# A change to a kernel

A Trainium2 kernel in raw Bass. Each change is traced through the code before it is run; then its result is given, and at the end why.

## The inputs

From the reference program:

~~~python
kernel_name = 'mk_dlrm_tower_d1_rec_r8_1ddd2b'
~~~

The reference program's inputs, by name, type and shape:

~~~text
dense_ctx: float32 [512, 16]
ids: int32 [512, 39]
tbl_0: float32 [1000, 16]
tbl_1: float32 [1250, 16]
tbl_2: float32 [1250, 16]
tbl_3: float32 [12500, 16]
tbl_4: float32 [125000, 16]
tbl_5: float32 [12500, 16]
tbl_6: float32 [1250, 16]
tbl_7: float32 [125000, 16]
tbl_8: float32 [1250, 16]
tbl_9: float32 [12500, 16]
tbl_10: float32 [1000, 16]
tbl_11: float32 [12500, 16]
tbl_12: float32 [1250, 16]
tbl_13: float32 [12500, 16]
tbl_14: float32 [1250, 16]
tbl_15: float32 [12500, 16]
tbl_16: float32 [125000, 16]
tbl_17: float32 [12500, 16]
tbl_18: float32 [125000, 16]
tbl_19: float32 [12500, 16]
tbl_20: float32 [125000, 16]
tbl_21: float32 [1000, 16]
tbl_22: float32 [12500, 16]
tbl_23: float32 [12500, 16]
tbl_24: float32 [1250, 16]
tbl_25: float32 [1000, 16]
tbl_26: float32 [125000, 16]
tbl_27: float32 [1250, 16]
tbl_28: float32 [125000, 16]
tbl_29: float32 [12500, 16]
tbl_30: float32 [1000, 16]
tbl_31: float32 [1250, 16]
tbl_32: float32 [1000, 16]
tbl_33: float32 [1250, 16]
tbl_34: float32 [125000, 16]
tbl_35: float32 [1000, 16]
tbl_36: float32 [1000, 16]
tbl_37: float32 [1250, 16]
tbl_38: float32 [1250, 16]
W_top1: float32 [400, 512]
b_top1: float32 [512]
W_top2: float32 [512, 256]
b_top2: float32 [256]
W_top3: float32 [256, 1]
L0_rec_f0: float32 [1521, 128]
L0_rec_f1: float32 [4992, 128]
L0_rec_f2: float32 [4992, 128]
~~~

## The kernel

This version passes the check below.

~~~python
import concourse.bass as bass
from concourse import mybir
from contextlib import ExitStack
F0, D, MAPS = 39, 16, 128
B, CB, SB = 512, 32, 8
CHUNKS = B // CB
COLS = CB * D
SUBS = CB // SB
BT, PER_BT = 128, 128 // CB
PAIR, PAIRS = 2 * CB, B // (2 * CB)
PARTS = 3
FH, XH = (F0 + 1) // 2, 64
SHIFTS = (F0 + 1) // 2
T0 = (SHIFTS + 2) // 3
T0_ROWS = [min(3, SHIFTS - 3 * t) * F0 for t in range(T0)]
FG = (F0 + 3) // 4
FG_ROWS = [32 * min(4, F0 - 4 * i) for i in range(FG)]
GG = MAPS // 32
HALVES = 2 * FG
RING = 4
H1, H2 = 512, 256
POOL_LO = [(0, 1, 3, 4, 6, 7, 9, 10, 12, 13, 15, 16, 18, 19), (1, 3, 5, 8, 10, 12, 14, 16, 18),
           (0, 1, 3, 4, 6, 7, 9, 10, 12, 13, 15, 16, 18, 19), (1, 3, 5, 8, 10, 12, 14, 16, 18)]
GATHER_STEPS = 24
AHEAD_Z, AHEAD_POOL, AHEAD_DVE = 3, 2, 1
PAIR_AT = (0, 1, 3, 4, 5, 7, 8)
X1_AT = (1, 3, 4, 5, 7, 8, 9)
TURN_AT, TURNED_AT, S_AT, S_COPY_AT = ([base + 2 * s for s in range(SUBS)] for base in (1, 2, 3, 4))
OUT2_AT, H1_AT, H2_AT, Y_AT = (11, 12, 13), 15, 17, 19
SPLIT_AT = (5, 6, 7, 8)
X0_TURN_AT = (10, 12)
SEL_A = 0
SEL_B = SEL_A + 3 * F0
SEL_F = SEL_B + T0 * 3 * F0
SEL_3 = SEL_F + FG * 128
IDB = SEL_3 + F0 + 1
SEL_COLS = IDB + 128
def dlrm_tower(nc, dense_t, ids, first_rows, tables, w0a, w0b, w1, w2, wt1, wt1d, wt2, wt3, bt1, bt2, sel, eye_mask, y):
    fp32, bf16, f32r, i32 = mybir.dt.float32, mybir.dt.bfloat16, mybir.dt.float32r, mybir.dt.int32
    ALU, ACT, AX = mybir.AluOpType, mybir.ActivationFunctionType, mybir.AxisListType
    with ExitStack() as ctx:
        def sb(name, shape, dt=fp32):
            return ctx.enter_context(nc.sbuf_tensor(name, shape, dt))
        def bank(name):
            return ctx.enter_context(nc.psum_tensor(name, [128, 512], fp32))
        def sem(name):
            return ctx.enter_context(nc.semaphore(name))
        sel_sb = sb("sel_sb", [128, SEL_COLS], bf16)
        sel_a = sel_sb[:, SEL_A:SEL_A + 3 * F0]
        eye_sb = sb("eye_sb", [128, 128 + SB])
        eye = eye_sb[:, 0:128]
        mask = eye_sb[:, 128:128 + SB]
        w0_sb = sb("w0_sb", [3 * F0, T0, MAPS])
        w1_hi = sb("w1_hi", [128, FG * GG, MAPS], f32r)
        w1_lo = sb("w1_lo", [128, FG * GG, MAPS], f32r)
        w2_sb = sb("w2_sb", [128, F0, MAPS])
        wt1_sb = sb("wt1_sb", [128, 3, H1])
        wt1d_sb = sb("wt1d_sb", [D, H1])
        wt2_sb = sb("wt2_sb", [128, H1 // 128, H2])
        wt3_sb = sb("wt3_sb", [128, H2 // 128])
        bt1_sb = sb("bt1_sb", [128, H1 // 128])
        bt2_sb = sb("bt2_sb", [128, H2 // 128])
        dense_sb = sb("dense_sb", [D, B])
        ids_sb = sb("ids_sb", [128, PAIRS, FH], i32)
        first_rows_sb = sb("first_rows_sb", [128, 1, FH], i32)
        ids_now = sb("ids_now", [128, 1, FH], i32)
        e_sb = sb("e_sb", [128, FH, D])
        e_rest = sb("e_rest", [128, D, FH])
        e_parts = sb("e_parts", [128, D, XH], bf16)
        x0t = sb("x0t", [128, 4, COLS], bf16)
        a_sb = sb("a_sb", [3 * F0, COLS])
        z0_sb = sb("z0_sb", [3 * F0, COLS])
        x1_sb = sb("x1_sb", [128, 2, COLS])
        x1_rep = sb("x1_rep", [128, 2, GG, COLS])
        z_sb = sb("z_sb", [128, RING, 2, COLS])
        z_hi = sb("z_hi", [128, RING, 2, COLS], f32r)
        z_lo = sb("z_lo", [128, RING, 2, COLS], f32r)
        x2_sb = sb("x2_sb", [128, COLS])
        x2t_sb = sb("x2t_sb", [128, 2, 128 + F0 + 1])
        diag_sb = sb("diag_sb", [128, 2, SB, F0 + 1])
        s_sb = sb("s_sb", [128, FG * GG, BT])
        out0 = sb("out0", [128, BT])
        out2 = sb("out2", [128, BT])
        h1_sb = sb("h1_sb", [128, H1 // 128, BT])
        h2_sb = sb("h2_sb", [128, H2 // 128, BT])
        y_sb = sb("y_sb", [1, B])
        w0_raw = z_sb[0:3 * F0, :, :, :].rearrange("p r j c -> p (r j c)")
        w0a_raw = w0_raw[:, 0:T0 * MAPS].rearrange("p (t m) -> p t m", t=T0)
        w0b_raw = w0_raw[:, T0 * MAPS:2 * T0 * MAPS].rearrange("p (t m) -> p t m", t=T0)
        rep_ps = [bank("rep_ps0"), bank("rep_ps1")]
        pair_ps = bank("pair_ps")
        x1_ps = bank("x1_ps")
        x2_ps = [bank("x2_ps0"), bank("x2_ps1")]
        turn_ps = bank("turn_ps")
        s_ps = bank("s_ps")
        first_banks = [pair_ps, s_ps, x2_ps[0], x2_ps[1]]
        consts_in = sem("consts_in")
        ids_in = sem("ids_in")
        w0_in = sem("w0_in")
        w1_in = sem("w1_in")
        late_in = sem("late_in")
        ids_moved = sem("ids_moved")
        e_in = sem("e_in")
        e_step = sem("e_step")
        e_split = sem("e_split")
        turned = sem("turned")
        x0t_ready = sem("x0t_ready")
        w0_ready = sem("w0_ready")
        w1_hi_ready = sem("w1_hi_ready")
        w1_lo_ready = sem("w1_lo_ready")
        pads_ready = sem("pads_ready")
        a_done = sem("a_done")
        a_ready = sem("a_ready")
        pair_done = sem("pair_done")
        z0_ready = sem("z0_ready")
        x1_done = sem("x1_done")
        x1_ready = sem("x1_ready")
        x1_spread = [[sem(f"x1_spread{p}{jp}") for jp in range(2)] for p in range(2)]
        rep_done = sem("rep_done")
        z_ready = sem("z_ready")
        z_hi_ready = sem("z_hi_ready")
        z_lo_pool = sem("z_lo_pool")
        z_lo_dve = sem("z_lo_dve")
        l1_done = sem("l1_done")
        x2_ready = sem("x2_ready")
        sum0_done = sem("sum0_done")
        x2t_done = sem("x2t_done")
        x2t_ready = sem("x2t_ready")
        diag_ready = sem("diag_ready")
        s_done = sem("s_done")
        s_ready = sem("s_ready")
        out2_done = sem("out2_done")
        out2_ready = sem("out2_ready")
        h1_done = sem("h1_done")
        h1_ready = sem("h1_ready")
        h2_done = sem("h2_done")
        h2_ready = sem("h2_ready")
        y_done = sem("y_done")
        y_ready = sem("y_ready")
        y_stored = sem("y_stored")
        def on_pool(n):
            return n % HALVES in POOL_LO[n // HALVES % PER_BT]
        per_tile = {pool_has: sum(on_pool(n) == pool_has for n in range(HALVES * PER_BT)) for pool_has in (True, False)}
        def wait_z_lo(eng, t, n):
            mine = on_pool(n)
            whole = n // (HALVES * PER_BT)
            count = per_tile[mine] * whole + sum(on_pool(i) == mine for i in range(n - whole * HALVES * PER_BT + 1))
            eng.wait_ge(z_lo_pool if mine else z_lo_dve, per_tile[mine] * t + count)
        LATE = 8
        SPREADS = 16 * 2 * 4
        def exists(t, k):
            return not isinstance(t, int) or 0 <= 4 * t + k < CHUNKS
        def slots(eng, one, first=None):
            one(0, -2)
            if first:
                first()
            one(0, -1)
            one(0, 0)
            with eng.Fori(0, B // BT - 1) as t:
                for k in range(1, PER_BT + 1):
                    one(t, k)
            for k in range(1, PER_BT + 1):
                one(B // BT - 1, k)
        block = ctx.enter_context(nc.Block())
        @block.sync
        def _(sp):
            sp.dma_start(sel_sb[:, :], sel.bitcast(bf16)).then_inc(consts_in, 16)
            sp.dma_start(eye_sb[:, :], eye_mask).then_inc(consts_in, 16)
            sp.dma_start(w0a_raw, w0a).then_inc(w0_in, 16)
            sp.dma_start(w0b_raw, w0b).then_inc(w0_in, 16)
            sp.dma_start(s_sb[:, :, :], w1).then_inc(w1_in, 16)
            sp.dma_start(w2_sb[:, :, :], w2).then_inc(late_in, 16)
            sp.dma_start(wt1_sb[:, :, :], wt1).then_inc(late_in, 16)
            sp.dma_start(wt1d_sb[:, :], wt1d).then_inc(late_in, 16)
            sp.dma_start(wt2_sb[:, :, :], wt2).then_inc(late_in, 16)
            sp.dma_start(wt3_sb[:, :], wt3).then_inc(late_in, 16)
            sp.dma_start(bt1_sb[:, :], bt1).then_inc(late_in, 16)
            sp.dma_start(bt2_sb[:, :], bt2).then_inc(late_in, 16)
            sp.dma_start(dense_sb[:, :], dense_t).then_inc(late_in, 16)
            def slot(t, k):
                n = k + 1
                if exists(t, n):
                    sp.wait_ge(x1_ready, 4 * t + n + 1)
                    for j in range(GG):
                        for r in range(4):
                            sp.dma_start(x1_rep[32 * r:32 * r + 32, n % 2, j, :],
                                         x1_sb[32 * j:32 * j + 32, n % 2, :]).then_inc(x1_spread[n % 2][j // 2], 16)
            slots(sp, slot)
            sp.wait_ge(y_ready, B // BT)
            sp.dma_start(y, y_sb[:, :]).then_inc(y_stored, 16)
            sp.wait_ge(y_stored, 16)
        @block.gpsimd
        def _(pool):
            pool.dma_start(ids_sb[:, :, :], ids).then_inc(ids_in, 16)
            pool.dma_start(first_rows_sb[:, :, :], first_rows).then_inc(ids_in, 16)
            nc.gpsimd.memset(e_sb[:, FH - 1, :], 0.0).then_inc(pads_ready, 1)
            nc.gpsimd.memset(e_parts[:, :, PARTS * FH:], 0.0).then_inc(pads_ready, 1)
            for half in range(2):
                nc.gpsimd.memset(x2t_sb[:, half, 128 + F0:], 1.0).then_inc(pads_ready, 1)
            pool.wait_ge(ids_in, 32)
            def gather(pair, step):
                if step == 0:
                    if not isinstance(pair, int) or pair > 0:
                        pool.wait_ge(e_split, pair)
                    nc.gpsimd.tensor_tensor(ids_now[:, :, :], ids_sb[:, bass.ds(pair, 1), :],
                                            first_rows_sb[:, :, :], ALU.add).then_inc(ids_moved, 1)
                    return
                for i in range(FH * (step - 1) // (GATHER_STEPS - 1), FH * step // (GATHER_STEPS - 1)):
                    rows = 128 if FH + i < F0 else XH
                    pool.indirect_dma_start(
                        out=e_sb[0:rows, i, :], out_offset=None, in_=tables,
                        in_offset=bass.IndirectOffsetOnAxis(ap=ids_now[0:rows, 0, i:i + 1], axis=0)).then_inc(e_in, 16)
            gather(0, 0)
            pool.wait_ge(pads_ready, 4)
            pool.wait_ge(ids_moved, 1)
            for step in range(1, GATHER_STEPS):
                gather(0, step)
            def slot(t, k):
                for h in range(HALVES):
                    if k % 2 == 1 and h == 1 and exists(t, k + 3):
                        pool.wait_ge(ids_moved, 2 * t + (k + 3) // 2 + 1)
                    if h in S_AT and exists(t, k - 1):
                        s = S_AT.index(h)
                        pool.wait_ge(x2t_ready, SUBS * 4 * t + SUBS * (k - 1) + s + 1)
                        nc.gpsimd.tensor_tensor(
                            diag_sb[:, s % 2, :, :],
                            x2t_sb[:, s % 2, 128:].rearrange("p (a f) -> p a f", a=1).broadcast_to([128, SB, F0 + 1]),
                            mask.rearrange("p (b a) -> p b a", a=1).broadcast_to([128, SB, F0 + 1]),
                            ALU.mult).then_inc(diag_ready, 1)
                    n = HALVES * k + h + AHEAD_POOL
                    if exists(t, k + (h + AHEAD_POOL) // HALVES) and on_pool(n):
                        pool.wait_ge(z_hi_ready, HALVES * 4 * t + n + 1)
                        if not isinstance(t, int) or HALVES * 4 * t + n >= RING:
                            pool.wait_ge(l1_done, HALVES * 4 * t + n + 1 - RING)
                        nc.gpsimd.tensor_tensor(z_lo[:, n % RING, :, :], z_sb[:, n % RING, :, :],
                                                z_hi[:, n % RING, :, :].bitcast(fp32),
                                                ALU.subtract).then_inc(z_lo_pool, 1)
                    if k % 2 == 1 and exists(t, k + 3):
                        gather(2 * t + (k + 3) // 2, h)
                    if k % 2 == 0 and k > -2 and h < GATHER_STEPS - HALVES and exists(t, k + 2):
                        gather(2 * t + (k + 2) // 2, HALVES + h)
            slots(pool, slot)
        @block.scalar
        def _(act):
            act.wait_ge(w1_in, 16)
            nc.scalar.activation(w1_hi[:, :, :], s_sb[:, :, :], ACT.Copy).then_inc(w1_hi_ready, 1)
            def slot(t, k):
                for h in range(HALVES):
                    if h == 0 and exists(t, k - 1):
                        act.wait_ge(l1_done, HALVES * 4 * t + HALVES * k)
                        nc.scalar.activation(x2_sb[:, :], x2_ps[(k - 1) % 2][:, :], ACT.Copy).then_inc(x2_ready, 1)
                    if h in TURNED_AT and exists(t, k - 1):
                        s = TURNED_AT.index(h)
                        act.wait_ge(x2t_done, SUBS * 4 * t + SUBS * (k - 1) + s + 1)
                        nc.scalar.activation(x2t_sb[:, s % 2, 0:128 + F0], turn_ps[:, 0:128 + F0], ACT.Copy)\
                            .then_inc(x2t_ready, 1)
                    if h in S_COPY_AT and exists(t, k - 1):
                        s = S_COPY_AT.index(h)
                        act.wait_ge(s_done, SUBS * 4 * t + SUBS * (k - 1) + s + 1)
                        at = (k - 1) % PER_BT * CB + s * SB
                        nc.scalar.activation(s_sb[:, 0:F0 + 1, at:at + SB].rearrange("p f b -> p b f"),
                                             s_ps[:, 0:SB * (F0 + 1)].rearrange("p (b f) -> p b f", b=SB),
                                             ACT.Copy).then_inc(s_ready, 1)
                    if h == X1_AT[-1] and exists(t, k + 1):
                        act.wait_ge(x1_done, 4 * t + k + 2)
                        if not isinstance(t, int) or 4 * t + k + 1 >= 2:
                            for jp in range(2):
                                act.wait_ge(x1_spread[(k + 1) % 2][jp], SPREADS * (2 * t) + SPREADS * ((k + 1) // 2))
                            act.wait_ge(sum0_done, 4 * t + k)
                        nc.scalar.activation(x1_sb[:, (k + 1) % 2, :], x1_ps[:, :], ACT.Copy).then_inc(x1_ready, 1)
                    if k % 2 == 0 and h - 1 in X0_TURN_AT and exists(t, k + 2):
                        part = X0_TURN_AT.index(h - 1)
                        act.wait_ge(turned, 4 * t + k + 2 + part + 1)
                        for q in range(2):
                            last = nc.scalar.activation(
                                x0t[:, (k + 2 + q) % 4, :].rearrange("p (s d b) -> p d s b", s=SUBS, d=D)
                                [:, D // 2 * part:D // 2 * (part + 1), :, :],
                                turn_ps[:, :].rearrange("p (d q s b) -> p d q s b", d=D // 2, q=2, s=SUBS)
                                [:, :, q, :, :], ACT.Copy)
                        last.then_inc(x0t_ready, 1)
                    if h == 19 and exists(t, k + 2):
                        act.wait_ge(a_done, 4 * t + k + 3)
                        nc.scalar.activation(a_sb[:, :], pair_ps[0:3 * F0, :], ACT.Copy).then_inc(a_ready, 1)
                    if k == PER_BT and h == OUT2_AT[-1] + 1:
                        act.wait_ge(out2_done, t + 1)
                        nc.scalar.activation(out2[:, :], s_ps[:, 0:BT], ACT.Copy).then_inc(out2_ready, 1)
                    if k == PER_BT and h == H1_AT + 1:
                        act.wait_ge(late_in, 16 * LATE)
                        act.wait_ge(h1_done, t + 1)
                        for m in range(H1 // 128):
                            last = nc.scalar.activation(h1_sb[:, m, :], turn_ps[:, m * BT:(m + 1) * BT], ACT.Relu,
                                                        bias=bt1_sb[:, m:m + 1])
                        last.then_inc(h1_ready, 1)
                    if k == PER_BT and h == H2_AT + 1:
                        act.wait_ge(h2_done, t + 1)
                        for m in range(H2 // 128):
                            last = nc.scalar.activation(h2_sb[:, m, :], s_ps[:, m * BT:(m + 1) * BT], ACT.Relu,
                                                        bias=bt2_sb[:, m:m + 1])
                        last.then_inc(h2_ready, 1)
                    n = HALVES * k + h + AHEAD_Z
                    if exists(t, k + (h + AHEAD_Z) // HALVES):
                        act.wait_ge(z_ready, HALVES * 4 * t + n + 1)
                        if not isinstance(t, int) or HALVES * 4 * t + n >= RING:
                            act.wait_ge(l1_done, HALVES * 4 * t + n + 1 - RING)
                        nc.scalar.activation(z_hi[:, n % RING, :, :], z_sb[:, n % RING, :, :],
                                             ACT.Copy).then_inc(z_hi_ready, 1)
                if k == PER_BT:
                    act.wait_ge(y_done, t + 1)
                    row = t * BT if isinstance(t, int) else act.snap(t * BT)
                    nc.scalar.activation(y_sb[:, bass.ds(row, BT)], turn_ps[0:1, 0:BT], ACT.Copy).then_inc(y_ready, 1)
            slots(act, slot)
        @block.vector
        def _(dve):
            dve.wait_ge(w0_in, 32)
            nc.vector.tensor_tensor(w0_sb[:, :, :], w0a_raw, w0b_raw, ALU.add).then_inc(w0_ready, 1)
            dve.wait_ge(w1_hi_ready, 1)
            nc.vector.tensor_tensor(w1_lo[:, :, :], s_sb[:, :, :], w1_hi[:, :, :].bitcast(fp32),
                                    ALU.subtract).then_inc(w1_lo_ready, 1)
            e_df = e_sb[:, :, :].rearrange("p f d -> p d f")
            def split(pair, step):
                def part(i):
                    return e_parts[:, :, FH * i:FH * (i + 1)]
                if step == 0:
                    dve.wait_ge(e_in, 16 * FH * pair + 16 * FH)
                    if not isinstance(pair, int) or pair > 0:
                        dve.wait_ge(turned, 2 * pair)
                    nc.vector.tensor_copy(part(0), e_df).then_inc(e_step, 1)
                    dve.wait_ge(e_step, 3 * pair + 1)
                if step == 1:
                    nc.vector.tensor_tensor(e_rest[:, :, :], e_df, part(0), ALU.subtract).then_inc(e_step, 1)
                    dve.wait_ge(e_step, 3 * pair + 2)
                if step == 2:
                    nc.vector.tensor_copy(part(1), e_rest[:, :, :]).then_inc(e_step, 1)
                    dve.wait_ge(e_step, 3 * pair + 3)
                if step == 3:
                    nc.vector.tensor_tensor(part(2), e_rest[:, :, :], part(1), ALU.subtract).then_inc(e_split, 1)
            dve.wait_ge(pads_ready, 4)
            for step in range(4):
                split(0, step)
            def slot(t, k):
                for h in range(HALVES):
                    if exists(t, k + (h + AHEAD_Z) // HALVES):
                        n = HALVES * k + h + AHEAD_Z
                        i, jp = n % HALVES // 2, n % 2
                        dve.wait_ge(rep_done, FG * 4 * t + n // 2 + 1)
                        if n % HALVES < 2:
                            at = k + 1
                            dve.wait_ge(x1_spread[at % 2][jp], SPREADS * (2 * t) + SPREADS * (at // 2 + 1))
                        if not isinstance(t, int) or HALVES * 4 * t + n >= RING:
                            dve.wait_ge(z_hi_ready, HALVES * 4 * t + n + 1 - RING)
                            wait_z_lo(dve, t, n - RING)
                        nc.vector.tensor_tensor(
                            z_sb[:, n % RING, :, :],
                            rep_ps[n // 2 % 2][:, :].rearrange("p (a c) -> p a c", a=1).broadcast_to([128, 2, COLS]),
                            x1_rep[:, n // HALVES % 2, 2 * jp:2 * jp + 2, :],
                            ALU.mult).then_inc(z_ready, 1)
                    if h in PAIR_AT and k != -1 and exists(t, k + 1):
                        i = PAIR_AT.index(h)
                        rows = T0_ROWS[i]
                        dve.wait_ge(pair_done, T0 * 4 * t + T0 * (k + 1) + i + 1)
                        nc.vector.tensor_tensor(z0_sb[0:rows, :], pair_ps[0:rows, :], a_sb[0:rows, :],
                                                ALU.mult).then_inc(z0_ready, 1)
                    n = HALVES * k + h + AHEAD_DVE
                    if exists(t, k + (h + AHEAD_DVE) // HALVES) and not on_pool(n):
                        dve.wait_ge(z_hi_ready, HALVES * 4 * t + n + 1)
                        if not isinstance(t, int) or HALVES * 4 * t + n >= RING:
                            dve.wait_ge(l1_done, HALVES * 4 * t + n + 1 - RING)
                        nc.vector.tensor_tensor(z_lo[:, n % RING, :, :], z_sb[:, n % RING, :, :],
                                                z_hi[:, n % RING, :, :].bitcast(fp32),
                                                ALU.subtract).then_inc(z_lo_dve, 1)
                    if h == 3 and exists(t, k - 1):
                        at = (k - 1) % PER_BT * CB
                        dve.wait_ge(x1_ready, 4 * t + k)
                        nc.vector.tensor_reduce(
                            out0[:, at:at + CB].rearrange("p (s b) -> p s b", s=SUBS),
                            x1_sb[:, (k - 1) % 2, :].rearrange("p (s d b) -> p s b d", s=SUBS, d=D),
                            axis=AX.X, op=ALU.add).then_inc(sum0_done, 1)
                    if k % 2 == 0 and k > -2 and h in SPLIT_AT and exists(t, k + 2):
                        split(2 * t + (k + 2) // 2, SPLIT_AT.index(h))
            def first_pairs():
                dve.wait_ge(w0_ready, 1)
                dve.wait_ge(a_ready, 1)
                for i, rows in enumerate(T0_ROWS):
                    dve.wait_ge(pair_done, i + 1)
                    nc.vector.tensor_tensor(z_sb[0:rows, i // 2, i % 2, :], first_banks[i % 4][0:rows, :],
                                            a_sb[0:rows, :], ALU.mult).then_inc(z0_ready, 1)
            slots(dve, slot, first_pairs)
        @block.tensor
        def _(pe):
            pe.wait_ge(consts_in, 32)
            def slot(t, k):
                for h in range(HALVES):
                    i = h // 2
                    turns_x0 = k % 2 == 0 and h in X0_TURN_AT and exists(t, k + 2)
                    if turns_x0 and h == X0_TURN_AT[0]:
                        pe.wait_ge(e_split, 2 * t + (k + 2) // 2 + 1)
                        if exists(t, k - 1):
                            pe.wait_ge(x2t_ready, SUBS * 4 * t + SUBS * k)
                    if turns_x0 and h == X0_TURN_AT[1]:
                        pe.wait_ge(x0t_ready, 4 * t + k + 3)
                    if h % 2 == 0 and exists(t, k + (i + 2) // FG):
                        g = FG * k + i + 2
                        at = (k + (i + 2) // FG) % 4
                        f = (i + 2) % FG
                        if g % FG == 0:
                            pe.wait_ge(x0t_ready, 4 * t + 2 * ((k + 1) // 2 + 1))
                        if not isinstance(t, int) or FG * 4 * t + g >= 2:
                            pe.wait_ge(z_ready, HALVES * 4 * t + 2 * (g - 1))
                        nc.tensor.matmul(rep_ps[g % 2][:, :], sel_sb[:, SEL_F + 128 * f:SEL_F + 128 * (f + 1)],
                                         x0t[:, at, :], start=True, stop=True).then_inc(rep_done, 1)
                    if h in X1_AT and k != -1 and exists(t, k + 1):
                        q = X1_AT.index(h)
                        rows = T0_ROWS[q]
                        pe.wait_ge(z0_ready, T0 * 4 * t + T0 * (k + 1) + q + 1)
                        if q == 0:
                            pe.wait_ge(x1_ready, 4 * t + k + 1)
                        mm = nc.tensor.matmul(x1_ps[:, :], w0_sb[0:rows, q, :], z0_sb[0:rows, :],
                                              start=(q == 0), stop=(q == T0 - 1))
                        if q == T0 - 1:
                            mm.then_inc(x1_done, 1)
                    if h in PAIR_AT and k != -1 and exists(t, k + 1):
                        q = PAIR_AT.index(h)
                        rows = T0_ROWS[q]
                        if q == 0:
                            pe.wait_ge(a_ready, 4 * t + k + 2)
                        nc.tensor.matmul(pair_ps[0:rows, :],
                                         sel_sb[:, SEL_B + 3 * F0 * q:SEL_B + 3 * F0 * q + rows],
                                         x0t[:, (k + 1) % 4, :], start=True, stop=True).then_inc(pair_done, 1)
                    if h in TURN_AT and exists(t, k - 1):
                        s = TURN_AT.index(h)
                        if s == 0:
                            pe.wait_ge(x2_ready, 4 * t + k)
                            pairs = 2 * t + (k + 1) // 2 + 1
                            pe.wait_ge(x0t_ready, 2 * (pairs if not isinstance(t, int) else min(pairs, PAIRS)))
                        else:
                            pe.wait_ge(x2t_ready, SUBS * 4 * t + SUBS * (k - 1) + s)
                        nc.tensor.transpose(turn_ps[:, 0:128], x2_sb[:, 128 * s:128 * s + 128], eye)
                        nc.tensor.matmul(turn_ps[:, 128:128 + F0], x0t[:, (k - 1) % 4, 128 * s:128 * s + 128],
                                         sel_sb[:, SEL_3:SEL_3 + F0], start=True, stop=True).then_inc(x2t_done, 1)
                    if turns_x0:
                        part = X0_TURN_AT.index(h)
                        for d in range(D // 2):
                            for half in range(2):
                                rows = slice(XH * half, XH * (half + 1))
                                mm = nc.tensor.matmul(turn_ps[rows, PAIR * d:PAIR * (d + 1)],
                                                      e_parts[rows, D // 2 * part + d, :],
                                                      sel_sb[rows, IDB + XH * half:IDB + XH * half + PAIR],
                                                      start=True, stop=True)
                        mm.then_inc(turned, 1)
                    if h == 19 and exists(t, k + 2):
                        pe.wait_ge(x0t_ready, 4 * t + 2 * ((k + 2) // 2 + 1))
                        nc.tensor.matmul(pair_ps[0:3 * F0, :], sel_a, x0t[:, (k + 2) % 4, :],
                                         start=True, stop=True).then_inc(a_done, 1)
                    if k == PER_BT and h in OUT2_AT:
                        q = OUT2_AT.index(h)
                        if q == 0:
                            pe.wait_ge(late_in, 16 * LATE)
                            pe.wait_ge(s_ready, SUBS * 4 * t + SUBS * PER_BT)
                        for f in range(F0 * q // len(OUT2_AT), F0 * (q + 1) // len(OUT2_AT)):
                            mm = nc.tensor.matmul(s_ps[:, 0:BT], w2_sb[:, f, :], s_sb[:, f, :],
                                                  start=(f == 0), stop=(f == F0 - 1))
                        if f == F0 - 1:
                            mm.then_inc(out2_done, 1)
                    if k == PER_BT and h == H1_AT:
                        pe.wait_ge(out2_ready, t + 1)
                        pe.wait_ge(sum0_done, 4 * t + 4)
                        if exists(t, k + 2):
                            pe.wait_ge(x0t_ready, 4 * t + k + 4)
                        for m in range(H1 // 128):
                            cols = slice(m * 128, (m + 1) * 128)
                            to = turn_ps[:, m * BT:(m + 1) * BT]
                            nc.tensor.matmul(to, wt1_sb[:, 0, cols], out0[:, :], start=True, stop=False)
                            nc.tensor.matmul(to, wt1_sb[:, 1, cols], s_sb[:, F0, :], start=False, stop=False)
                            nc.tensor.matmul(to, wt1_sb[:, 2, cols], out2[:, :], start=False, stop=False)
                            mm = nc.tensor.matmul(to, wt1d_sb[:, cols], dense_sb[:, bass.ds(t * BT, BT)],
                                                  start=False, stop=True)
                        mm.then_inc(h1_done, 1)
                    if k == PER_BT and h == H2_AT:
                        pe.wait_ge(h1_ready, t + 1)
                        for m in range(H2 // 128):
                            for q in range(H1 // 128):
                                mm = nc.tensor.matmul(s_ps[:, m * BT:(m + 1) * BT], wt2_sb[:, q, m * 128:(m + 1) * 128],
                                                      h1_sb[:, q, :], start=(q == 0), stop=(q == H1 // 128 - 1))
                        mm.then_inc(h2_done, 1)
                    if k == PER_BT and h == Y_AT:
                        pe.wait_ge(h2_ready, t + 1)
                        for q in range(H2 // 128):
                            mm = nc.tensor.matmul(turn_ps[0:1, 0:BT], wt3_sb[:, q:q + 1], h2_sb[:, q, :],
                                                  start=(q == 0), stop=(q == H2 // 128 - 1))
                        mm.then_inc(y_done, 1)
                    if exists(t, k):
                        n = HALVES * k + h
                        if n == 0 and isinstance(t, int) and t == 0:
                            pe.wait_ge(w1_lo_ready, 1)
                        wait_z_lo(pe, t, n)
                        rows = FG_ROWS[i]
                        for jj in range(2):
                            w = GG * i + 2 * (h % 2) + jj
                            acc = x2_ps[k % 2][:, :]
                            hi, lo = z_hi[0:rows, n % RING, jj, :], z_lo[0:rows, n % RING, jj, :]
                            nc.tensor.matmul(acc, w1_hi[0:rows, w, :], hi, start=(w == 0), stop=False)
                            nc.tensor.matmul(acc, w1_hi[0:rows, w, :], lo, start=False, stop=False)
                            mm = nc.tensor.matmul(acc, w1_lo[0:rows, w, :], hi, start=False,
                                                  stop=(w == FG * GG - 1))
                        mm.then_inc(l1_done, 1)
                    if h in S_AT and exists(t, k - 1):
                        s = S_AT.index(h)
                        pe.wait_ge(diag_ready, SUBS * 4 * t + SUBS * (k - 1) + s + 1)
                        if s > 0:
                            pe.wait_ge(s_ready, SUBS * 4 * t + SUBS * (k - 1) + s)
                        nc.tensor.matmul(s_ps[:, 0:SB * (F0 + 1)], x2t_sb[:, s % 2, 0:128],
                                         diag_sb[:, s % 2, :, :].rearrange("p b f -> p (b f)"),
                                         start=True, stop=True).then_inc(s_done, 1)
            def first_pairs():
                def select(i):
                    if i >= 4:
                        pe.wait_ge(z0_ready, i - 3)
                    nc.tensor.matmul(first_banks[i % 4][0:T0_ROWS[i], :],
                                     sel_sb[:, SEL_B + 3 * F0 * i:SEL_B + 3 * F0 * i + T0_ROWS[i]],
                                     x0t[:, 0, :], start=True, stop=True).then_inc(pair_done, 1)
                pe.wait_ge(a_ready, 1)
                for i in range(4):
                    select(i)
                pe.wait_ge(w0_ready, 1)
                for i, rows in enumerate(T0_ROWS):
                    pe.wait_ge(z0_ready, i + 1)
                    mm = nc.tensor.matmul(x1_ps[:, :], w0_sb[0:rows, i, :], z_sb[0:rows, i // 2, i % 2, :],
                                          start=(i == 0), stop=(i == T0 - 1))
                    if i + 4 < T0:
                        select(i + 4)
                mm.then_inc(x1_done, 1)
            slots(pe, slot, first_pairs)
def constants():
    import numpy as np
    one = 0x3F80
    sel = np.zeros((128, SEL_COLS), np.uint16)
    f = np.arange(F0)
    for part in range(PARTS):
        row = f // FH * XH + part * FH + f % FH
        for s in range(3):
            sel[row, SEL_A + s * F0 + f] = one
        for s in range(SHIFTS):
            sel[row[(f + s) % F0], SEL_B + s * F0 + f] = one
        for field in range(F0):
            sel[row[field], SEL_F + 32 * field:SEL_F + 32 * (field + 1)] = one
        sel[row, SEL_3 + f] = one
    sel[np.arange(128), IDB + np.arange(128)] = one
    eye_mask = np.zeros((128, 128 + SB), np.float32)
    eye_mask[np.arange(128), np.arange(128)] = 1
    eye_mask[np.arange(128), 128 + np.arange(128) % SB] = 1
    return sel, eye_mask
def kernel(dense_ctx, ids, W_top1, b_top1, W_top2, b_top2, W_top3, L0_rec_f0, L0_rec_f1, L0_rec_f2, **tables):
    import numpy as np
    import concourse.bacc as bacc
    from concourse.bass_utils import run_bass_kernel_spmd
    sel, eye_mask = constants()
    f = np.arange(F0)
    def pair_rows(w, mirrored):
        out = np.zeros((3 * F0, T0, MAPS), np.float32)
        for s in range(1 if mirrored else 0, SHIFTS):
            g = (f + s) % F0
            out[s % 3 * F0 + f, s // 3] = w[g * F0 + f if mirrored else f * F0 + g]
        return out
    f0, f1, f2 = (np.asarray(a) for a in (L0_rec_f0, L0_rec_f1, L0_rec_f2))
    padded = np.zeros((4 * FG, MAPS, MAPS), np.float32)
    padded[0:F0] = f1.reshape(F0, MAPS, MAPS)
    def by_half(a):
        a = np.concatenate([a, np.zeros((len(a), 2 * FH - F0), np.int32)], axis=1)
        return a.reshape(-1, PAIR, 2, FH).transpose(2, 1, 0, 3).reshape(2 * PAIR, -1, FH)
    table_rows = [len(tables[f"tbl_{i}"]) for i in range(F0)]
    first_rows = np.array([sum(table_rows[:i]) for i in range(F0)], np.int32)
    arrays = {
        "dense_t": np.asarray(dense_ctx).T,
        "ids_in": by_half(np.asarray(ids)),
        "first_rows": by_half(np.tile(first_rows, (PAIR, 1))),
        "tables": np.concatenate([np.asarray(tables[f"tbl_{i}"]) for i in range(F0)]),
        "w0a": pair_rows(f0, False),
        "w0b": pair_rows(f0, True),
        "w1": padded.reshape(FG, 4, GG, 32, MAPS).transpose(1, 3, 0, 2, 4).reshape(128, FG * GG, MAPS),
        "w2": f2.reshape(F0, MAPS, MAPS).transpose(1, 0, 2),
        "wt1": np.asarray(W_top1)[0:3 * MAPS].reshape(3, MAPS, H1).transpose(1, 0, 2),
        "wt1d": np.asarray(W_top1)[3 * MAPS:],
        "wt2": np.asarray(W_top2).reshape(H1 // 128, 128, H2).transpose(1, 0, 2),
        "wt3": np.asarray(W_top3).reshape(H2 // 128, 128).T,
        "bt1": np.asarray(b_top1).reshape(H1 // 128, 128).T,
        "bt2": np.asarray(b_top2).reshape(H2 // 128, 128).T,
        "sel": sel,
        "eye_mask": eye_mask,
    }
    arrays = {"in_" + n: np.ascontiguousarray(a) for n, a in arrays.items()}
    nc = bacc.Bacc("TRN2", target_bir_lowering=False, num_devices=1)
    a = {n: nc.dram_tensor(n, x.shape, mybir.dt.from_np(x.dtype), kind="ExternalInput").ap() for n, x in arrays.items()}
    y = nc.dram_tensor("out_y", (1, B), mybir.dt.float32, kind="ExternalOutput").ap()
    dlrm_tower(nc, a["in_dense_t"], a["in_ids_in"], a["in_first_rows"], a["in_tables"], a["in_w0a"], a["in_w0b"],
               a["in_w1"], a["in_w2"], a["in_wt1"], a["in_wt1d"], a["in_wt2"], a["in_wt3"], a["in_bt1"], a["in_bt2"],
               a["in_sel"], a["in_eye_mask"], y)
    r = run_bass_kernel_spmd(nc, [arrays], core_ids=[0])
    return r.results[0]["out_y"].reshape(B, 1)
~~~

## The check

Each version is built for the chip and then run in the instruction-level simulator with its race detector on. The run must end, and the outputs must be finite and agree with the reference within bounds. A version can fail by a data race, a semaphore race, a deadlock, NaN or inf, wrong values, a read of memory that it has not written, or a refusal by the build. The simulator fills memory that was never written with NaN and refuses most reads of bytes that still belong to an earlier tile.

## Change 1, to the kernel above

~~~diff
--- before.py
+++ after.py
@@ -25,8 +25,8 @@
 AHEAD_Z, AHEAD_POOL, AHEAD_DVE = 3, 2, 1
 PAIR_AT = (0, 1, 3, 4, 5, 7, 8)
 X1_AT = (1, 3, 4, 5, 7, 8, 9)
-TURN_AT, TURNED_AT, S_AT, S_COPY_AT = ([base + 2 * s for s in range(SUBS)] for base in (1, 2, 3, 4))
-OUT2_AT, H1_AT, H2_AT, Y_AT = (11, 12, 13), 15, 17, 19
+OUT2_AT, H1_AT, H2_AT, Y_AT = range(11, 21), 22, 24, 33
+SUM0_AT = 6
 SPLIT_AT = (5, 6, 7, 8)
 X0_TURN_AT = (10, 12)
 SEL_A = 0
@@ -35,6 +35,9 @@
 SEL_3 = SEL_F + FG * 128
 IDB = SEL_3 + F0 + 1
 SEL_COLS = IDB + 128
+def s_at(k):
+    start = 5 if k == 1 else 1
+    return [[start + i + 2 * s for s in range(SUBS)] for i in range(4)]
 def dlrm_tower(nc, dense_t, ids, first_rows, tables, w0a, w0b, w1, w2, wt1, wt1d, wt2, wt3, bt1, bt2, sel, eye_mask, y):
     fp32, bf16, f32r, i32 = mybir.dt.float32, mybir.dt.bfloat16, mybir.dt.float32r, mybir.dt.int32
     ALU, ACT, AX = mybir.AluOpType, mybir.ActivationFunctionType, mybir.AxisListType
@@ -154,13 +157,20 @@
             one(0, -2)
             if first:
                 first()
-            one(0, -1)
-            one(0, 0)
-            with eng.Fori(0, B // BT - 1) as t:
+            for k in range(-1, PER_BT + 1):
+                one(0, k)
+            with eng.Fori(1, B // BT - 1) as t:
                 for k in range(1, PER_BT + 1):
                     one(t, k)
             for k in range(1, PER_BT + 1):
                 one(B // BT - 1, k)
+            one(B // BT, 1)
+        def mlp_step(t, k, h):
+            if k == PER_BT:
+                return t, h
+            if k == 1 and (not isinstance(t, int) or t > 0):
+                return t - 1, HALVES + h
+            return None, None
         block = ctx.enter_context(nc.Block())
         @block.sync
         def _(sp):
@@ -216,11 +226,13 @@
             for step in range(1, GATHER_STEPS):
                 gather(0, step)
             def slot(t, k):
+                turn_at, turned_at, diag_at, copy_at = s_at(k)
                 for h in range(HALVES):
+                    tile, step = mlp_step(t, k, h)
                     if k % 2 == 1 and h == 1 and exists(t, k + 3):
                         pool.wait_ge(ids_moved, 2 * t + (k + 3) // 2 + 1)
-                    if h in S_AT and exists(t, k - 1):
-                        s = S_AT.index(h)
+                    if h in diag_at and exists(t, k - 1):
+                        s = diag_at.index(h)
                         pool.wait_ge(x2t_ready, SUBS * 4 * t + SUBS * (k - 1) + s + 1)
                         nc.gpsimd.tensor_tensor(
                             diag_sb[:, s % 2, :, :],
@@ -245,17 +257,19 @@
             act.wait_ge(w1_in, 16)
             nc.scalar.activation(w1_hi[:, :, :], s_sb[:, :, :], ACT.Copy).then_inc(w1_hi_ready, 1)
             def slot(t, k):
+                turn_at, turned_at, diag_at, copy_at = s_at(k)
                 for h in range(HALVES):
+                    tile, step = mlp_step(t, k, h)
                     if h == 0 and exists(t, k - 1):
                         act.wait_ge(l1_done, HALVES * 4 * t + HALVES * k)
                         nc.scalar.activation(x2_sb[:, :], x2_ps[(k - 1) % 2][:, :], ACT.Copy).then_inc(x2_ready, 1)
-                    if h in TURNED_AT and exists(t, k - 1):
-                        s = TURNED_AT.index(h)
+                    if h in turned_at and exists(t, k - 1):
+                        s = turned_at.index(h)
                         act.wait_ge(x2t_done, SUBS * 4 * t + SUBS * (k - 1) + s + 1)
                         nc.scalar.activation(x2t_sb[:, s % 2, 0:128 + F0], turn_ps[:, 0:128 + F0], ACT.Copy)\
                             .then_inc(x2t_ready, 1)
-                    if h in S_COPY_AT and exists(t, k - 1):
-                        s = S_COPY_AT.index(h)
+                    if h in copy_at and exists(t, k - 1):
+                        s = copy_at.index(h)
                         act.wait_ge(s_done, SUBS * 4 * t + SUBS * (k - 1) + s + 1)
                         at = (k - 1) % PER_BT * CB + s * SB
                         nc.scalar.activation(s_sb[:, 0:F0 + 1, at:at + SB].rearrange("p f b -> p b f"),
@@ -281,22 +295,27 @@
                     if h == 19 and exists(t, k + 2):
                         act.wait_ge(a_done, 4 * t + k + 3)
                         nc.scalar.activation(a_sb[:, :], pair_ps[0:3 * F0, :], ACT.Copy).then_inc(a_ready, 1)
-                    if k == PER_BT and h == OUT2_AT[-1] + 1:
-                        act.wait_ge(out2_done, t + 1)
+                    if step == OUT2_AT[-1] + 1:
+                        act.wait_ge(out2_done, tile + 1)
                         nc.scalar.activation(out2[:, :], s_ps[:, 0:BT], ACT.Copy).then_inc(out2_ready, 1)
-                    if k == PER_BT and h == H1_AT + 1:
+                    if step == H1_AT + 1:
                         act.wait_ge(late_in, 16 * LATE)
-                        act.wait_ge(h1_done, t + 1)
+                        act.wait_ge(h1_done, tile + 1)
                         for m in range(H1 // 128):
                             last = nc.scalar.activation(h1_sb[:, m, :], turn_ps[:, m * BT:(m + 1) * BT], ACT.Relu,
                                                         bias=bt1_sb[:, m:m + 1])
                         last.then_inc(h1_ready, 1)
-                    if k == PER_BT and h == H2_AT + 1:
-                        act.wait_ge(h2_done, t + 1)
+                    if step == H2_AT + 1:
+                        act.wait_ge(h2_done, tile + 1)
                         for m in range(H2 // 128):
                             last = nc.scalar.activation(h2_sb[:, m, :], s_ps[:, m * BT:(m + 1) * BT], ACT.Relu,
                                                         bias=bt2_sb[:, m:m + 1])
                         last.then_inc(h2_ready, 1)
+                    if step == Y_AT + 1:
+                        act.wait_ge(y_done, tile + 1)
+                        row = tile * BT if isinstance(t, int) else act.snap(tile * BT)
+                        nc.scalar.activation(y_sb[:, bass.ds(row, BT)], turn_ps[0:1, 0:BT],
+                                             ACT.Copy).then_inc(y_ready, 1)
                     n = HALVES * k + h + AHEAD_Z
                     if exists(t, k + (h + AHEAD_Z) // HALVES):
                         act.wait_ge(z_ready, HALVES * 4 * t + n + 1)
@@ -304,10 +323,6 @@
                             act.wait_ge(l1_done, HALVES * 4 * t + n + 1 - RING)
                         nc.scalar.activation(z_hi[:, n % RING, :, :], z_sb[:, n % RING, :, :],
                                              ACT.Copy).then_inc(z_hi_ready, 1)
-                if k == PER_BT:
-                    act.wait_ge(y_done, t + 1)
-                    row = t * BT if isinstance(t, int) else act.snap(t * BT)
-                    nc.scalar.activation(y_sb[:, bass.ds(row, BT)], turn_ps[0:1, 0:BT], ACT.Copy).then_inc(y_ready, 1)
             slots(act, slot)
         @block.vector
         def _(dve):
@@ -338,7 +353,9 @@
             for step in range(4):
                 split(0, step)
             def slot(t, k):
+                turn_at, turned_at, diag_at, copy_at = s_at(k)
                 for h in range(HALVES):
+                    tile, step = mlp_step(t, k, h)
                     if exists(t, k + (h + AHEAD_Z) // HALVES):
                         n = HALVES * k + h + AHEAD_Z
                         i, jp = n % HALVES // 2, n % 2
@@ -368,7 +385,9 @@
                         nc.vector.tensor_tensor(z_lo[:, n % RING, :, :], z_sb[:, n % RING, :, :],
                                                 z_hi[:, n % RING, :, :].bitcast(fp32),
                                                 ALU.subtract).then_inc(z_lo_dve, 1)
-                    if h == 3 and exists(t, k - 1):
+                    if h == SUM0_AT and exists(t, k - 1):
+                        if tile is not None:
+                            dve.wait_ge(h1_done, tile + 1)
                         at = (k - 1) % PER_BT * CB
                         dve.wait_ge(x1_ready, 4 * t + k)
                         nc.vector.tensor_reduce(
@@ -388,8 +407,13 @@
         @block.tensor
         def _(pe):
             pe.wait_ge(consts_in, 32)
+            def wait_x0_turned(t, k):
+                pairs = 2 * t + (k + 1) // 2 + 1
+                pe.wait_ge(x0t_ready, 2 * (pairs if not isinstance(t, int) else min(pairs, PAIRS)))
             def slot(t, k):
+                turn_at, turned_at, diag_at, copy_at = s_at(k)
                 for h in range(HALVES):
+                    tile, step = mlp_step(t, k, h)
                     i = h // 2
                     turns_x0 = k % 2 == 0 and h in X0_TURN_AT and exists(t, k + 2)
                     if turns_x0 and h == X0_TURN_AT[0]:
@@ -426,12 +450,13 @@
                         nc.tensor.matmul(pair_ps[0:rows, :],
                                          sel_sb[:, SEL_B + 3 * F0 * q:SEL_B + 3 * F0 * q + rows],
                                          x0t[:, (k + 1) % 4, :], start=True, stop=True).then_inc(pair_done, 1)
-                    if h in TURN_AT and exists(t, k - 1):
-                        s = TURN_AT.index(h)
+                    if h in turn_at and exists(t, k - 1):
+                        s = turn_at.index(h)
                         if s == 0:
                             pe.wait_ge(x2_ready, 4 * t + k)
-                            pairs = 2 * t + (k + 1) // 2 + 1
-                            pe.wait_ge(x0t_ready, 2 * (pairs if not isinstance(t, int) else min(pairs, PAIRS)))
+                            wait_x0_turned(t, k)
+                            if tile is not None and k == 1:
+                                pe.wait_ge(h1_ready, tile + 1)
                         else:
                             pe.wait_ge(x2t_ready, SUBS * 4 * t + SUBS * (k - 1) + s)
                         nc.tensor.transpose(turn_ps[:, 0:128], x2_sb[:, 128 * s:128 * s + 128], eye)
@@ -451,8 +476,8 @@
                         pe.wait_ge(x0t_ready, 4 * t + 2 * ((k + 2) // 2 + 1))
                         nc.tensor.matmul(pair_ps[0:3 * F0, :], sel_a, x0t[:, (k + 2) % 4, :],
                                          start=True, stop=True).then_inc(a_done, 1)
-                    if k == PER_BT and h in OUT2_AT:
-                        q = OUT2_AT.index(h)
+                    if step is not None and step in OUT2_AT:
+                        q = OUT2_AT.index(step)
                         if q == 0:
                             pe.wait_ge(late_in, 16 * LATE)
                             pe.wait_ge(s_ready, SUBS * 4 * t + SUBS * PER_BT)
@@ -461,29 +486,28 @@
                                                   start=(f == 0), stop=(f == F0 - 1))
                         if f == F0 - 1:
                             mm.then_inc(out2_done, 1)
-                    if k == PER_BT and h == H1_AT:
-                        pe.wait_ge(out2_ready, t + 1)
-                        pe.wait_ge(sum0_done, 4 * t + 4)
-                        if exists(t, k + 2):
-                            pe.wait_ge(x0t_ready, 4 * t + k + 4)
+                    if step == H1_AT:
+                        pe.wait_ge(out2_ready, tile + 1)
+                        pe.wait_ge(sum0_done, 4 * tile + 4)
+                        wait_x0_turned(t, k)
                         for m in range(H1 // 128):
                             cols = slice(m * 128, (m + 1) * 128)
                             to = turn_ps[:, m * BT:(m + 1) * BT]
                             nc.tensor.matmul(to, wt1_sb[:, 0, cols], out0[:, :], start=True, stop=False)
                             nc.tensor.matmul(to, wt1_sb[:, 1, cols], s_sb[:, F0, :], start=False, stop=False)
                             nc.tensor.matmul(to, wt1_sb[:, 2, cols], out2[:, :], start=False, stop=False)
-                            mm = nc.tensor.matmul(to, wt1d_sb[:, cols], dense_sb[:, bass.ds(t * BT, BT)],
+                            mm = nc.tensor.matmul(to, wt1d_sb[:, cols], dense_sb[:, bass.ds(tile * BT, BT)],
                                                   start=False, stop=True)
                         mm.then_inc(h1_done, 1)
-                    if k == PER_BT and h == H2_AT:
-                        pe.wait_ge(h1_ready, t + 1)
+                    if step == H2_AT:
+                        pe.wait_ge(h1_ready, tile + 1)
                         for m in range(H2 // 128):
                             for q in range(H1 // 128):
                                 mm = nc.tensor.matmul(s_ps[:, m * BT:(m + 1) * BT], wt2_sb[:, q, m * 128:(m + 1) * 128],
                                                       h1_sb[:, q, :], start=(q == 0), stop=(q == H1 // 128 - 1))
                         mm.then_inc(h2_done, 1)
-                    if k == PER_BT and h == Y_AT:
-                        pe.wait_ge(h2_ready, t + 1)
+                    if step == Y_AT:
+                        pe.wait_ge(h2_ready, tile + 1)
                         for q in range(H2 // 128):
                             mm = nc.tensor.matmul(turn_ps[0:1, 0:BT], wt3_sb[:, q:q + 1], h2_sb[:, q, :],
                                                   start=(q == 0), stop=(q == H2 // 128 - 1))
@@ -503,8 +527,10 @@
                             mm = nc.tensor.matmul(acc, w1_lo[0:rows, w, :], hi, start=False,
                                                   stop=(w == FG * GG - 1))
                         mm.then_inc(l1_done, 1)
-                    if h in S_AT and exists(t, k - 1):
-                        s = S_AT.index(h)
+                    if h in diag_at and exists(t, k - 1):
+                        s = diag_at.index(h)
+                        if s == 0 and tile is not None and k == 1:
+                            pe.wait_ge(h2_ready, tile + 1)
                         pe.wait_ge(diag_ready, SUBS * 4 * t + SUBS * (k - 1) + s + 1)
                         if s > 0:
                             pe.wait_ge(s_ready, SUBS * 4 * t + SUBS * (k - 1) + s)
~~~

### Trace

1. Hunks, in order.
   - Constants: `OUT2_AT` becomes `range(11, 21)`, `H1_AT` 22, `H2_AT` 24, `Y_AT` 33. `SUM0_AT = 6` is new, and the four S lists go.
   - `s_at(k)`: start 5 at k = 1, otherwise 1.
   - `slots`: t = 0 is unrolled, `Fori(1, 3)`, then t = 3, then `one(4, 1)`. `mlp_step` is new.
   - Pool: the diag step reads its place from `s_at`.
   - ACT: x2t_sb and s_sb copies move; the out2, h1, h2 and y copies go by `step` and `tile`. The y copy moves from the slot's end to step 34.
   - DVE: the out0 reduce moves from h = 3 to `SUM0_AT`, with a new wait on h1_done.
   - PE: `wait_x0_turned` is factored out. New waits on h1_ready before the first transpose into turn_ps and on h2_ready before the first matmul into s_ps, both with `k == 1`. The out2, H1, H2 and Y matmuls go by `step`.

2. Numbers: F0 = 39, FG = 10, HALVES = 20, SUBS = 4, PER_BT = 4, CHUNKS = 16, PAIRS = 8. At k = 4 the step equals h, 0..19. At k = 1 of the next tile it is 20 + h. So out2 runs at h = 11..19 of slot (t, 4) and h = 0 of (t+1, 1); H1 is at h = 2, its copy at h = 3; H2 at h = 4, its copy at h = 5; Y at h = 13, its copy at h = 14. For k = 1 the lists are 5,7,9,11; 6,8,10,12; 7,9,11,13; 8,10,12,14.

3. Loop cover. Does `one(4, 1)` do stray work? `exists(4, 0)` asks 16 < 16, which is false, as for every larger k, so only steps 20..39 of tile 3 run. `mlp_step(0, 1, h)` gives None, and `None == OUT2_AT[-1] + 1` is false. With t a register, tile is `t - 1`, an expression of the sort already used in waits. Tiles 0..3 each get one y copy, so `y_ready` can reach 4. Closed.

4. `wait_x0_turned` at H1. For (1, 1): pairs = 2 + 1 + 1 = 4, so x0t_ready >= 8. Pairs 0..3 are turned at k = -2, k = 0, k = 2 and k = 4 of tile 0, two increments each, giving 8. For (4, 1): min(10, 8) = 8, so 16, which is the final total. Closed by `min(pairs, PAIRS)`.

5. s_ps. Does anything write it between out2's first and last matmul? The S matmuls at k = 4 sit at h = 3..9, and out2 begins at 11 after `pe.wait_ge(s_ready, SUBS * 4 * t + SUBS * PER_BT)`. At k = 1 the next S matmul is at h = 7, behind `h2_ready`. H2 at h = 4 overwrites s_ps after h1_ready, which ACT raises after its out2 copy. Closed.

6. s_sb. The next tile's columns are first written by ACT at h = 8 of k = 1, after s_done from the PE matmul at h = 7. H1's read of `s_sb[:, F0, :]` is at h = 2 on the same PE queue, and the Trainium skill states that matmuls start and complete in program order. Closed.

7. turn_ps at k = 1. H1 at h = 2 follows the x0 turns through step 4's wait; the first transpose at h = 5 waits for h1_ready of that tile. Y at h = 13 writes `turn_ps[0:1, 0:BT]`; ACT's copy for s = 3 reads the same bank at h = 12. Y itself waits only on `h2_ready`, raised at h = 5, and the PE's `x2t_ready`-backed wait through `diag_ready` for s = 3 comes after Y in the h = 13 body. Whether some z wait orders them is less clear: z_lo for n = 12 rests on z_hi issued by ACT at h = 9, before that copy. This is a possible overlap in slot (1, 1) or later.

8. out0. The reduce now has `if tile is not None: dve.wait_ge(h1_done, tile + 1)`. The purpose at k = 1 is to hold the new tile's overwrite until H1 of the previous tile has read out0. At (1, 1), tile = 0, so h1_done >= 1: consistent with H1 at h = 2. But is tile None at other k? For k = 2 and 3 it is. For k = 4 `mlp_step` returns `t, h`, so tile = t.

9. Run tile 0 on DVE. At (0, 1) tile is None, sum0_done becomes 1. At (0, 2) and (0, 3) it becomes 2 and 3. At (0, 4), h = 6, `exists(0, 3)` holds, tile = 0, so DVE waits for h1_done >= 1 before the fourth reduce.

10. Who raises h1_done? Only the PE block `if step == H1_AT`, with H1_AT = 22, reached for tile 0 in slot (1, 1) at h = 2. It stands behind `pe.wait_ge(sum0_done, 4 * tile + 4)`, that is 4. The fourth increment of sum0_done is the very reduce that DVE has not issued. Does any other line increment either semaphore? `sum0_done` is incremented only by that tensor_reduce and `h1_done` only by H1's last matmul. The two PE waits added beside this one carry `and k == 1`; this one has no such condition, so the circle stands.

11. The PE may not even get to slot (1, 1): DVE also makes z_sb, so at (0, 4) z stops a few halves past h = 6, and PE stalls on z_lo, with ACT and Pool behind it. No engine can release DVE.

12. Does anything break earlier? Before (0, 4) only the chunk-0 chain at k = 1 and the later reduce have changed. The chain keeps its spacing of two; x2_sb is rewritten at k = 2 only after `l1_done` covers slot 1, whose PE work includes the transpose at h = 11. ACT's x1_sb copy at h = 9 waits for `sum0_done`, made at DVE h = 6. New operands are the old ones. Nothing fails there.

13. Weighing: step 7 is possible but lies in slot (1, 1), past the stop. The circle of steps 9 and 10 is met on every schedule in slot (0, 4). The forecast is a deadlock between DVE's wait on h1_done and PE's wait on sum0_done.

Verdict before the run: it deadlocks (chance of passing: 2 in 100).

### Result

The version deadlocked.

~~~text
DeadlockException: Deadlock detected!
simulate(): machine quiescent with 39 timeline(s) still parked — deadlock:
  core 0 I-151: parked on SemWait { wait: SyncWait { sync_type: semaphore, id: 120, ant_name: Some("x1_ready"), wait_mode: sem_ge_imm, wait_value: Some(6), wait_reg: None }, receive_overhead_ns: 0 }
  core 0 I-1768: parked on SemWait { wait: SyncWait { sync_type: semaphore, id: 126, ant_name: Some("z_ready"), wait_mode: sem_ge_imm, wait_value: Some(91), wait_reg: None }, receive_overhead_ns: 4 }
  core 0 I-3311: parked on SemWait { wait: SyncWait { sync_type: semaphore, id: 140, ant_name: Some("h1_done"), wait_mode: sem_ge_imm, wait_value: Some(1), wait_reg: None }, receive_overhead_ns: 11 }
  core 0 I-5849: parked on SemWait { wait: SyncWait { sync_type: semaphore, id: 118, ant_name: Some("z0_ready"), wait_mode: sem_ge_imm, wait_value: Some(41), wait_reg: None }, receive_overhead_ns: 29 }
~~~

## Trying a fix

Step 10's circle: I-3311 is DVE on `h1_done` >= 1. `z_ready` 91 is ACT at h = 7 of (0, 4), and `z0_ready` 41 is PE at h = 8, not step 11's z_lo. The overwrite guard belongs at k == 1. Step 7's overlap on `turn_ps` needs mending too.

~~~diff
--- before.py
+++ after.py
@@ -26,5 +26,5 @@
 PAIR_AT = (0, 1, 3, 4, 5, 7, 8)
 X1_AT = (1, 3, 4, 5, 7, 8, 9)
-OUT2_AT, H1_AT, H2_AT, Y_AT = range(11, 21), 22, 24, 33
+OUT2_AT, H1_AT, H2_AT, Y_AT = range(11, 21), 22, 24, 34
 SUM0_AT = 6
 SPLIT_AT = (5, 6, 7, 8)
@@ -387,5 +387,5 @@
                                                 ALU.subtract).then_inc(z_lo_dve, 1)
                     if h == SUM0_AT and exists(t, k - 1):
-                        if tile is not None:
+                        if tile is not None and k == 1:
                             dve.wait_ge(h1_done, tile + 1)
                         at = (k - 1) % PER_BT * CB
~~~

The fourth reduce of a tile no longer waits for H1, and the next tile's first reduce still does. Y moves to h = 14, behind the PE's wait on `diag_ready` for s = 3, which follows ACT's last `turn_ps` copy. Its own copy at h = 15 precedes `x2_ready` of k = 2. At (4, 1) no transpose runs. The main risk is another fault that the early stop hid in the register loop. Chance of passing: 88 in 100.

The patched version passed the check.

The run confirms that no circle remains in the semaphores and that nothing the early stop hid fails the check; the patched version was not run on a chip. The patch cures the fault and adds no wait. Its one change of placement is that Y and its copy come one step of h later, at h = 14 and h = 15. The change of `Y_AT` to 34 was not tested alone, so the run does not prove that it was needed.

## Why change 1 failed

The deciding rule comes from the code: a wait must not stand, in its own engine's program order, ahead of an instruction that the awaited increment needs. A chip would hang too, since the cycle is in the semaphores themselves; the Trainium skill's page on debugging hangs names unsatisfiable waits as a cause.

Before the change, ACT took its h1 copy at h = 16 of slot k = 4, and the z_hi_ready waits on DVE held the next tile's reduce behind it.

The trace in hindsight. Steps 9 and 10 decided it: the k = 4 wait and the single source of each semaphore.

Step 11 is false in "PE stalls on z_lo, with ACT and Pool behind it". PE is parked on z0_ready, and ACT waits directly on z_ready.

Step 13 is false in "PE's wait on sum0_done". PE never reaches that wait; it stops in slot (0, 4). The dependence on sum0_done is real but lies ahead of it.

Step 7's doubt is sound in the code: Y writes turn_ps at h = 13 with no wait on the ACT copy placed at h = 12. The patched version does not have it, since Y at h = 14 follows the diag_ready wait for s = 3. Whether the check would report the overlap was not run: the deadlock came first, and the patched version moved Y.

To carry over. When work of one tile is carried into the next tile's slots and a new wait guards a buffer's reuse, check in every slot where its condition holds that the awaited increment does not itself need the instruction being held back.
